# A change to a kernel

A Trainium2 kernel in raw Bass. Each change is traced through the code before it is run; then its result is given, and at the end why.

## The inputs

From the reference program:

~~~python
kernel_name = 'mk_gnn_preln_d1_gnn_r32_ac0c36'
~~~

The reference program's inputs, by name, type and shape:

~~~text
x: float32 [50000, 128]
src: int32 [50000]
dst: int32 [50000]
edge_attr_128: float32 [50000, 128]
L0_gnn_W1: float32 [256, 128]
L0_gnn_b1: float32 [128]
L0_gnn_W2: float32 [128, 128]
L0_gnn_b2: float32 [128]
L0_gnn_W3: float32 [128, 128]
L0_gnn_b3: float32 [128]
L0_gnn_ln_gamma: float32 [128]
L0_gnn_ln_beta: float32 [128]
~~~

## The kernel

This version passes the check below. Parts that the changes do not touch are left out, as marked.

~~~python
from contextlib import ExitStack
import concourse.bass as bass
from concourse import mybir
P = 128
ALU = mybir.AluOpType
ACT = mybir.ActivationFunctionType
AX_X = mybir.AxisListType.X
F32 = mybir.dt.float32
BF16 = mybir.dt.bfloat16
I32 = mybir.dt.int32
F32R = mybir.dt.float32r
ROWS = 4
GROUP = P * ROWS
WIN_QUADS = (22, 22, 22, 22, 20, 20)
WINS = len(WIN_QUADS)
WIDE = WIN_QUADS.count(WIN_QUADS[0])
QUADS = max(WIN_QUADS)
WIN_COLS = ROWS * QUADS
BLOCK = 4
EPS = 1e-5
UNROLL = 8
ACT_ROWS = 2
X_BUFS = 4
EDGE_BUFS = 4
OUT_BUFS = 4
PAIR = 2
KEEP = 8
LOOP_FROM = 6
LOAD_X_AHEAD = 5
LOAD_E_AHEAD = 4
GEN_COLS = 10
GEN_EDGE_BUFS = 4
class Turn:
    def __init__(self, g, phase=None, whole=None, general=False):
        self.g, self.phase, self.whole, self.general = g, phase, whole, general
    def ring(self, n):
        return 0 if self.general else self.phase % n
    def round(self, n):
        if self.general:
            return self.g
        return self.whole * (UNROLL // n) + self.phase // n
    def depth(self, n):
        return 1 if self.general else n
def wait_count(eng, sem, value):
    if isinstance(value, int) and value <= 0:
        return
    eng.wait_ge(sem, value)
def gnn_layer(nc, x, dst, edge, w1_dram, b1, w2, b2, w3, b3, gamma, beta, out):
    N, D = x.shape
    E = edge.shape[0]
    assert D == P and N % ROWS == 0 and E % BLOCK == 0
    GROUPS = -(-N // GROUP)
    LAST = GROUPS - 1
    LAST_BASE = N - GROUP
    LAST_SKIP = (LAST * GROUP - LAST_BASE) // ROWS
    DST_PARTS = 125
    RUN = E // DST_PARTS
    RUN_BLOCKS = RUN // BLOCK
    assert E % DST_PARTS == 0 and RUN % BLOCK == 0 and GROUPS <= P
    assert N <= 1 << 16 and RUN_BLOCKS <= P
    LAST_BLOCK = (E - P) // BLOCK
    SPAN = P // BLOCK
    assert sum(WIN_QUADS) == P and len(set(WIN_QUADS[WIDE:])) == 1 and (E - P) % BLOCK == 0
    FULL_BOUNDS = LAST * WINS
    LAST_FIRST = FULL_BOUNDS + 1
    BOUNDS = LAST_FIRST + WINS + 1
    WINDOWS = BOUNDS - 1
    TILES = -(-WINDOWS // P)
    TILE_ROWS = [min(P, WINDOWS - P * k) for k in range(TILES)]
    EARLY_TILES = 2
    EARLY = EARLY_TILES * P
    LATE = BOUNDS - EARLY
    assert EARLY < FULL_BOUNDS and max(EARLY, LATE) <= 512
    GEN_BATCHES = RUN // GEN_COLS
    assert RUN % GEN_COLS == 0 and GEN_BATCHES % GEN_EDGE_BUFS == 0
    LOOP_TURNS = (LAST - LOAD_X_AHEAD - LOOP_FROM) // UNROLL * UNROLL
    LOOP_TO = LOOP_FROM + LOOP_TURNS
    x_rows = x.rearrange("(q r) f -> q (r f)", r=ROWS)
    dst_runs = dst.rearrange("(q j) -> q j", j=RUN)
    edge_runs = edge.rearrange("(q j) f -> q (j f)", j=RUN)
    dst_flat = dst.rearrange("(e o) -> e o", o=1)
    with ExitStack() as ctx:
        def sb(name, shape, dt=F32):
            return ctx.enter_context(nc.sbuf_tensor(name, shape, dt))
        def ps(name, shape=(P, GROUP), dt=F32):
            return ctx.enter_context(nc.psum_tensor(name, list(shape), dt))
        def sem(name):
            return ctx.enter_context(nc.semaphore(name))
        w1 = sb("w1", [P, 2, P])
# ... lines 90 to 117 left out
        block_hi = sb("block_hi", [DST_PARTS, RUN_BLOCKS], BF16)
        block_lo = sb("block_lo", [DST_PARTS, RUN_BLOCKS], BF16)
        past_first = sb("past_first", [DST_PARTS, BOUNDS], BF16)
        run_pick = sb("run_pick", [DST_PARTS, BOUNDS], BF16)
# ... lines 122 to 129 left out
        faults_any = sb("faults_any", [1, 1])
# ... lines 131 to 163 left out
        h2_ps = ps("h2_ps")
        y_ps = [ps(f"y_ps{i}") for i in range(PAIR)]
# ... lines 166 to 174 left out
        s_ix = sem("index_steps")
# ... lines 176 to 208 left out
        s_biased = sem("y_ps_holds_b3")
        s_yps = sem("y_ps_ready")
        s_sq = sem("sum_sq_ready")
        s_std2 = sem("std2_ready")
        s_rstd2 = sem("rstd2_ready")
        s_scaled = sem("scaled_ready")
        s_out = sem("out_ready")
        s_ge = [sem(f"gen_edges_loaded{i}") for i in range(GEN_EDGE_BUFS)]
        s_ghot = sem("gen_hot_ready")
        s_gmm = sem("gen_batches_summed")
        s_grel = sem("gen_rel_steps")
        WEIGHT_LOADS = 9
        def all_turns(eng, turn):
            for i in range(-LOAD_E_AHEAD, LOOP_FROM):
                turn(lambda ahead, i=i: Turn(i + ahead, i + ahead, 0))
            with eng.Fori(0, LOOP_TURNS // UNROLL) as j:
                first = eng.snap(j * UNROLL)
                for u in range(UNROLL):
                    phase = LOOP_FROM + u
                    turn(lambda ahead, u=u, phase=phase: Turn(first + (phase + ahead), phase + ahead, j))
            for i in range(LOOP_TO, GROUPS + 4):
                turn(lambda ahead, i=i: Turn(i + ahead, i + ahead, 0))
        def there(t):
            return not isinstance(t.g, int) or 0 <= t.g < GROUPS
        def is_first(t):
            return isinstance(t.g, int) and t.g == 0
        def is_preloaded(t):
            return isinstance(t.g, int) and t.g < (1 if t.general else X_BUFS)
        def is_last(t):
            return isinstance(t.g, int) and t.g == LAST
        def kept(t):
            slot = t.g % KEEP if isinstance(t.g, int) else t.g & (KEEP - 1)
            if t.general:
                slot = 0
            return x_keep[:, bass.ds(slot, 1), :].rearrange("p o (r f) -> p (o r) f", r=ROWS)
        def add_kept(eng, t):
            eng.wait_ge(s_scaled, t.g + 1)
            eng.wait_ge(s_keep, t.g + 1)
            r = result[:, t.ring(OUT_BUFS), :, :]
            eng.tensor_tensor(r, r, kept(t), ALU.add).then_inc(s_out, 1)
        def store_result(eng, t, signal):
            skip = LAST_SKIP if is_last(t) else 0
            node = LAST_BASE + skip * ROWS if is_last(t) else t.g * GROUP
            eng.dma_start(out[bass.ds(node, GROUP - skip * ROWS), :].rearrange("(p r) f -> p (r f)", r=ROWS),
                          result[skip:P, t.ring(OUT_BUFS), :, :].rearrange("p r f -> p (r f)")) \
                .then_inc(signal, 16)
        def two_paths(eng, fast, general):
            eng.wait_ge(s_ix, IX_DONE)
            flag = eng.value_load(bad_i[0:1, 0:1], min_val=0, max_val=2 * P)
            with eng.If(flag < 1):
                fast()
            with eng.Else():
                general()
        def general_turns(eng, turn):
            turn(Turn(0, general=True))
            with eng.Fori(1, LAST) as g:
                turn(Turn(g, general=True))
            turn(Turn(LAST, general=True))
        IX_CLEAR = 1
        IX_PICK = (5, 7)
        IX_PAST = (8, 13)
        IX_ROWS = (10, 17)
        IX_STARTS = (12, 23)
        IX_FAULTS = 18
        IX_DONE = 20
        PREPARED = 2
        PARTS = (slice(0, EARLY), slice(EARLY, BOUNDS))
        TILE_PARTS = (range(0, EARLY_TILES), range(EARLY_TILES, TILES))
        block = ctx.enter_context(nc.Block())
        @block.sync
        def _(sp):
            sp.dma_start(dst_i[:, :], dst_runs).then_inc(s_dst, 16)
            with nc.allow_non_contiguous_dma("one first dst of each run"):
                sp.dma_start(next_i[0:DST_PARTS - 1, :], dst_runs[1:DST_PARTS, 0:1]).then_inc(s_next, 16)
            for tile, src in ((w1[:, 0, :], w1_dram[0:P, :]), (w1[:, 1, :], w1_dram[P:2 * P, :]),
                              (w2s[:, :], w2), (w3s[:, :], w3)):
                sp.dma_start(tile, src).then_inc(s_weights, 16)
            with nc.allow_non_contiguous_dma("a bias is a column"):
                for tile, src in ((b1c, b1), (b2c, b2)):
                    sp.dma_start(tile[:, :], src.rearrange("(p o) -> p o", o=1)).then_inc(s_weights, 16)
            for tile, src in ((b3_all, b3), (gamma_all, gamma), (beta_all, beta)):
                sp.dma_start(tile[:, :], bass.AP(src.tensor, 0, [[0, P], [1, P]])).then_inc(s_weights, 16)
            def is_hoisted(t):
                return isinstance(t.g, int) and t.g < EDGE_BUFS
            def load_windows(t):
                first = t.g * WINS
                _, starts = nc.values_load_multi_w_load_instructions(
                    start_i[0:1, bass.ds(first, WINS)], engines=[sp.engine],
                    min_val=0, max_val=E - P, skip_runtime_bounds_check_because="the index stage keeps starts within 0 and E - P")
                for w in range(WINS):
                    sp.dma_start(edges[:, t.ring(EDGE_BUFS), w, :], edge[bass.ds(starts[w], P), :]) \
                        .then_inc(s_e[t.ring(EDGE_BUFS)], 16)
            def load_edges(t):
                if not there(t) or is_hoisted(t):
                    return
                wait_count(sp, s_aggps, t.g - EDGE_BUFS + 1)
                load_windows(t)
            sp.wait_ge(s_ix, IX_STARTS[0])
            for g in range(EDGE_BUFS):
                load_windows(Turn(g, g, 0))
            def fast():
                def turn(at):
                    load_edges(at(LOAD_E_AHEAD))
                    if is_last(at(-2)):
                        sp.wait_ge(s_out, LAST + 1)
                        store_result(sp, at(-2), s_last_stored)
                        sp.wait_ge(s_last_stored, 16)
                sp.wait_ge(s_ix, IX_STARTS[1])
                all_turns(sp, turn)
            def general():
                for b in range(EDGE_BUFS):
                    sp.wait_ge(s_e[b], 16 * WINS)
                def turn(t):
                    with sp.Fori(0, GEN_BATCHES // GEN_EDGE_BUFS) as k:
                        for b in range(GEN_EDGE_BUFS):
                            sp.wait_ge(s_gmm, t.g * GEN_BATCHES + k * GEN_EDGE_BUFS + (b + 1))
                            sp.dma_start(gen_edges[:, b, :, :].rearrange("p c f -> p (c f)"),
                                         edge_runs[:, bass.ds((k * GEN_EDGE_BUFS + b) * GEN_COLS * P, GEN_COLS * P)]) \
                                .then_inc(s_ge[b], 16)
                general_turns(sp, turn)
            two_paths(sp, fast, general)
        @block.gpsimd
        def _(pool):
            groups = bound_row[:, 0:FULL_BOUNDS].rearrange("p (g w) -> p g w", w=WINS)
            wide, narrow = ROWS * WIN_QUADS[0], ROWS * WIN_QUADS[-1]
            pool.iota(groups[:, :, 0:WIDE], [[GROUP, LAST], [wide, WIDE]], base=0,
                      channel_multiplier=0, allow_small_or_imprecise_dtypes=True)
            pool.iota(groups[:, :, WIDE:WINS], [[GROUP, LAST], [narrow, WINS - WIDE]], base=WIDE * wide,
                      channel_multiplier=0, allow_small_or_imprecise_dtypes=True)
            pool.iota(bound_row[:, FULL_BOUNDS:LAST_FIRST], [[0, 1]], base=LAST * GROUP,
                      channel_multiplier=0, allow_small_or_imprecise_dtypes=True)
            pool.iota(bound_row[:, LAST_FIRST:LAST_FIRST + WIDE], [[wide, WIDE]], base=LAST_BASE,
                      channel_multiplier=0, allow_small_or_imprecise_dtypes=True)
            pool.iota(bound_row[:, LAST_FIRST + WIDE:BOUNDS], [[narrow, WINS - WIDE + 1]],
                      base=LAST_BASE + WIDE * wide,
                      channel_multiplier=0, allow_small_or_imprecise_dtypes=True).then_inc(s_iota, 1)
            for g in range(X_BUFS):
                pool.dma_start(x_in[:, g, :], x_rows[g * P:(g + 1) * P, :]).then_inc(s_x[g], 16)
# ... lines 347 to 352 left out
            pool.iota(group_node[:, :, :], [[1, ROWS], [ROWS, P]], base=0,
                      channel_multiplier=0, allow_small_or_imprecise_dtypes=True).then_inc(s_consts, 1)
            for part in range(2):
                pool.wait_ge(s_ix, IX_ROWS[part])
# ... lines 357 to 365 left out
            def wait_for_slot(t):
                if not there(t) or is_preloaded(t):
                    return
                wait_count(pool, s_hat, t.g - t.depth(X_BUFS) + 1)
                wait_count(pool, s_hat_act, t.g - t.depth(X_BUFS) + 1)
                wait_count(pool, s_keep, t.g - t.depth(X_BUFS) + 1)
            def load_x(t):
                if not there(t) or is_preloaded(t):
                    return
                row = LAST_BASE // ROWS if is_last(t) else t.g * P
                pool.dma_start(x_in[:, t.ring(X_BUFS), :], x_rows[bass.ds(row, P), :]) \
                    .then_inc(s_x[t.ring(X_BUFS)], 16)
            def wait_for_scaling(t):
                if not there(t):
                    return
                pool.wait_ge(s_nmean, t.g + 1)
            def keep_x(t):
                if not there(t):
                    return
                pool.wait_ge(s_x[t.ring(X_BUFS)], (t.round(X_BUFS) + 1) * 16)
                wait_count(pool, s_out, t.g - t.depth(KEEP) + 1)
                pool.tensor_tensor(kept(t), x_in[:, t.ring(X_BUFS), :].rearrange("p (r f) -> p r f", r=ROWS),
                                   beta_all[:, :].unsqueeze(1).to_broadcast([P, ROWS, P]), ALU.add) \
                    .then_inc(s_keep, 1)
            def store(t):
                pool.wait_ge(s_out, t.g + 1)
                store_result(pool, t, s_stored[t.ring(OUT_BUFS)])
            def add_and_store(t):
                if not there(t):
                    return
                add_kept(pool, t)
                store(t)
            def fast():
                def turn(at):
                    wait_for_slot(at(LOAD_X_AHEAD))
                    load_x(at(LOAD_X_AHEAD))
                    wait_for_scaling(at(2))
                    keep_x(at(3))
                    if not is_last(at(-2)):
                        add_and_store(at(-2))
                all_turns(pool, turn)
                for i in range(OUT_BUFS):
                    pool.wait_ge(s_stored[i], 16 * len(range(i, LAST, OUT_BUFS)))
            def general():
                def turn(t):
                    load_x(t)
                    keep_x(t)
                    add_and_store(t)
                general_turns(pool, turn)
                pool.wait_ge(s_stored[0], 16 * GROUPS)
            two_paths(pool, fast, general)
        @block.scalar
        def _(act):
# ... lines 419 to 433 left out
            act.wait_ge(s_prep, PREPARED)
            def std_x(t):
                if not there(t):
                    return
                act.wait_ge(s_var, t.g + 1)
                wait_count(act, s_rstd1, t.g - t.depth(PAIR) + 1)
                act.activation(std1[:, t.ring(PAIR), :], mean_var[:, t.ring(PAIR), :, 1], ACT.Sqrt,
                               bias=eps_col[:, :]).then_inc(s_std1, 1)
            def normalise_rows(t):
                if not there(t):
                    return
                act.wait_ge(s_nmean, t.g + 1)
                wait_count(act, s_xps, t.g - t.depth(PAIR) + 1)
                for r in range(ACT_ROWS):
                    last = act.activation(x_hat[:, t.ring(PAIR), r, :],
                                          x_in[:, t.ring(X_BUFS), r * P:(r + 1) * P], ACT.Identity,
                                          bias=neg_mean[:, t.ring(PAIR), r:r + 1],
                                          scale=rstd1[:, t.ring(PAIR), r:r + 1])
                last.then_inc(s_hat_act, 1)
            def relu_x(t):
                if not there(t):
                    return
                act.wait_ge(s_xps, t.g + 1)
                wait_count(act, s_h1ps, t.g - t.depth(PAIR) + 1)
                act.activation(x_hi[:, t.ring(PAIR), :], x_ps[t.ring(PAIR)][:, :], ACT.Relu).then_inc(s_xhi, 1)
            def copy_agg(t):
                if not there(t):
                    return
                act.wait_ge(s_aggps, t.g + 1)
                wait_count(act, s_h1ps, t.g - t.depth(PAIR) + 1)
                act.activation(agg_hi[:, t.ring(PAIR), :], agg_ps[t.ring(PAIR)][:, :], ACT.Copy).then_inc(s_agghi, 1)
            def relu_h1(t):
                if not there(t):
                    return
                act.wait_ge(s_h1ps, t.g + 1)
                wait_count(act, s_h2ps, t.g - t.depth(PAIR) + 1)
                act.activation(h1[:, t.ring(PAIR), :], h1_ps[:, :], ACT.Relu, bias=b1c[:, :]).then_inc(s_h1, 1)
            def relu_h2(t):
                if not there(t):
                    return
                act.wait_ge(s_h2ps, t.g + 1)
                wait_count(act, s_yps, t.g - t.depth(PAIR) + 1)
                act.activation(h2[:, t.ring(PAIR), :], h2_ps[:, :], ACT.Relu, bias=b2c[:, :]).then_inc(s_h2, 1)
            def place_b3(t):
                if not there(t):
                    return
                act.wait_ge(s_owned, 1 if is_first(t) else 2)
                wait_count(act, s_scaled, t.g - t.depth(PAIR) + 1)
                act.activation(y_ps[t.ring(PAIR)][:, :].rearrange("p (r f) -> p r f", r=ROWS),
                               b3c[:, :].unsqueeze(1).to_broadcast([P, ROWS, P]), ACT.Copy).then_inc(s_biased, 1)
            def sum_squares(t):
                if not there(t):
                    return
                act.wait_ge(s_yps, t.g + 1)
                for r in range(ROWS):
                    last = act.activation(squares[:, r, :], y_ps[t.ring(PAIR)][:, r * P:(r + 1) * P], ACT.Square,
                                          accum_out=sum_sq[:, t.ring(PAIR), r:r + 1])
                last.then_inc(s_sq, 1)
            def std_y(t):
                if not there(t):
                    return
                act.wait_ge(s_sq, t.g + 1)
                wait_count(act, s_rstd2, t.g - t.depth(PAIR) + 1)
                act.activation(std2[:, t.ring(PAIR), :], sum_sq[:, t.ring(PAIR), :], ACT.Sqrt,
                               bias=eps_col[:, :], scale=1.0 / D).then_inc(s_std2, 1)
            def fast():
                def turn(at):
                    ending = isinstance(at(0).g, int) and at(0).g >= LAST
                    if ending:
                        place_b3(at(-1))
                    sum_squares(at(-2))
                    std_y(at(-2))
                    relu_h1(at(0))
                    relu_x(at(1))
                    if not ending:
                        place_b3(at(-1))
                    copy_agg(at(1))
                    std_x(at(3))
                    normalise_rows(at(2))
                    relu_h2(at(0))
                all_turns(act, turn)
            def general():
                def turn(t):
                    for stage in (std_x, normalise_rows, relu_x, copy_agg, relu_h1, relu_h2, place_b3, sum_squares, std_y):
                        stage(t)
                general_turns(act, turn)
            two_paths(act, fast, general)
        @block.vector
        def _(dve):
            steps = [0]
            def step(ins):
                steps[0] += 1
                ins.then_inc(s_ix, 1)
                dve.wait_ge(s_ix, steps[0])
            dve.memset(ones_col[:, :], 1.0)
            dve.memset(ones_bf_col[:, :], 1.0)
            dve.memset(run_blocks_col[:, :], float(RUN_BLOCKS))
            dve.memset(faults[:, :], 0.0)
            dve.memset(eps_col[:, :], EPS)
            dve.memset(next_f[:, :], float(N))
            dve.memset(zeros[:, :], 0.0)
            step(dve.memset(zeros_bf[:, :], 0.0))
            assert steps[0] == IX_CLEAR
            dve.wait_ge(s_dst, 16)
            dve.wait_ge(s_next, 16)
            dve.tensor_copy(next_f[0:DST_PARTS - 1, :], next_i[0:DST_PARTS - 1, :])
            dve.tensor_copy(block_hi[:, :], dst_i[:, 0:RUN:BLOCK])
            dve.tensor_copy(first_f[:, :], dst_i[:, 0:1])
            step(dve.tensor_copy(dst_f[:, :], dst_i[:, :]))
            dve.tensor_tensor(block_lo[:, :], dst_f[:, 0:RUN:BLOCK], block_hi[:, :], ALU.subtract)
            step(dve.memset(first_f[0:1, :], -1.0))
            dve.wait_ge(s_iota, 1)
            for part in range(2):
# ... lines 547 to 551 left out
            def pass_blocks(part):
                cols = PARTS[part]
                dve.wait_ge(s_pick, part + 1)
                step(dve.tensor_tensor(past_block[:, cols], x_ps[part][0:RUN_BLOCKS, 0:cols.stop - cols.start],
                                       bound_row[0:RUN_BLOCKS, cols], ALU.is_lt))
                assert steps[0] == IX_PAST[part]
# ... lines 558 to 570 left out
            def find_first_blocks(part, counts):
                cols = PARTS[part]
                step(dve.tensor_scalar(start_f[:, cols], counts, -float(RUN_BLOCKS + 1), 0.0, ALU.add, ALU.max))
            def find_starts(to, of):
                return dve.tensor_scalar(start_i[:, to], start_f[:, of], float(LAST_BLOCK), float(BLOCK),
                                         ALU.min, ALU.mult)
# ... lines 577 to 579 left out
            dve.wait_ge(s_rank, 2)
            find_first_blocks(0, h1_ps[0:1, 0:EARLY])
            step(find_starts(slice(0, EARLY), slice(0, EARLY)))
            assert steps[0] == IX_STARTS[0]
            pass_blocks(1)
            dve.tensor_tensor(falls[:, RUN - 1:RUN], dst_f[:, RUN - 1:RUN], next_f[:, :], ALU.is_gt)
            step(dve.tensor_tensor(falls[:, 0:RUN - 1], dst_f[:, 0:RUN - 1], dst_f[:, 1:RUN], ALU.is_gt))
            step(dve.tensor_reduce(faults[0:DST_PARTS, TILES:TILES + 1], falls[:, :], AX_X, ALU.max))
            dve.wait_ge(s_rank, 3)
            find_rows(1, y_ps[1])
            ends = -(SPAN + RUN_BLOCKS + 0.5)
            dve.scalar_tensor_tensor(out=faults[:, 0:TILES - 1], in0=y_ps[1][:, TILES:2 * TILES - 1], scalar=ends,
                                     in1=row_f[:, 0:TILES - 1], op0=ALU.add, op1=ALU.is_gt)
            n = TILE_ROWS[TILES - 1]
            step(dve.scalar_tensor_tensor(out=faults[0:n, TILES - 1:TILES], in0=y_ps[1][0:n, 2 * TILES - 1:2 * TILES],
                                          scalar=ends, in1=row_f[0:n, TILES - 1:TILES], op0=ALU.add, op1=ALU.is_gt))
            assert steps[0] == IX_FAULTS
            dve.wait_ge(s_rank, 4)
            dve.wait_ge(s_faults, 1)
            step(dve.tensor_reduce(faults_any[:, :], agg_ps[1][0:1, 0:TILES + 1], AX_X, ALU.max))
            step(dve.tensor_copy(bad_i[:, :], faults_any[:, :]))
            assert steps[0] == IX_DONE
            find_first_blocks(1, h2_ps[0:1, 0:LATE])
            step(find_starts(slice(EARLY, FULL_BOUNDS), slice(EARLY, FULL_BOUNDS)))
            step(find_starts(slice(FULL_BOUNDS, GROUPS * WINS), slice(LAST_FIRST, WINDOWS)))
            assert steps[0] == IX_STARTS[1]
            dve.wait_ge(s_consts, 1)
            dve.wait_ge(s_bound, 1)
            def split_w1():
                dve.wait_ge(s_weights, 16 * WEIGHT_LOADS)
                dve.wait_ge(s_split, 1)
                dve.tensor_tensor(w1_lo[:, :, :], w1[:, :, :], w1_hi[:, :, :].bitcast(F32), ALU.subtract) \
                    .then_inc(s_split, 1)
            def subtract_bounds(k):
                n = TILE_ROWS[k]
                dve.wait_ge(s_win[k], 16)
                dve.tensor_scalar(dst_rel[0:n, k, :], dst_win[0:n, k, :], bound_col[0:n, k:k + 1], None,
                                  ALU.subtract).then_inc(s_rel, 1)
            def copy_first_located():
                dve.wait_ge(s_turned, 1)
                dve.tensor_copy(dst_loc[:, 0:P], y_ps[0][:, 0:P]).then_inc(s_loc, 1)
                dve.wait_ge(s_loc, 1)
            def copy_located():
                dve.wait_ge(s_turned, 2)
                dve.tensor_copy(dst_loc[:, P:FULL_BOUNDS], y_ps[1][:, 0:FULL_BOUNDS - P])
                dve.tensor_copy(dst_loc[:, FULL_BOUNDS:GROUPS * WINS], y_ps[1][:, LAST_FIRST - P:WINDOWS - P]) \
                    .then_inc(s_loc, 1)
            def x_rows_of(t):
                return x_in[:, t.ring(X_BUFS), :].rearrange("p (r f) -> p r f", r=ROWS)
            def x_stats(t):
                if not there(t):
                    return
                dve.wait_ge(s_x[t.ring(X_BUFS)], (t.round(X_BUFS) + 1) * 16)
                for r in range(ROWS):
                    last = dve.bn_stats(stats[:, t.ring(PAIR), r, :], x_rows_of(t)[:, r, :])
                last.then_inc(s_stats, 1)
                dve.wait_ge(s_stats, t.g + 1)
            def x_mean_var(t):
                if not there(t):
                    return
                for r in range(ROWS):
                    last = dve.bn_aggr(mean_var[:, t.ring(PAIR), r, :], stats[:, t.ring(PAIR), r, :])
                last.then_inc(s_var, 1)
            def reciprocal_x(t):
                if not there(t):
                    return
                dve.wait_ge(s_std1, t.g + 1)
                wait_count(dve, s_hat_act, t.g - t.depth(PAIR) + 1)
                dve.reciprocal(rstd1[:, t.ring(PAIR), :], std1[:, t.ring(PAIR), :]).then_inc(s_rstd1, 1)
            def negative_mean(t):
                if not there(t):
                    return
                dve.wait_ge(s_rstd1, t.g + 1)
                dve.scalar_tensor_tensor(out=neg_mean[:, t.ring(PAIR), :], in0=mean_var[:, t.ring(PAIR), 0:ACT_ROWS, 0],
                                         scalar=-1.0, in1=rstd1[:, t.ring(PAIR), 0:ACT_ROWS],
                                         op0=ALU.mult, op1=ALU.mult).then_inc(s_nmean, 1)
            def normalise(t):
                if not there(t):
                    return
                wait_count(dve, s_xps, t.g - t.depth(PAIR) + 1)
                for r in range(ACT_ROWS, ROWS):
                    last = dve.tensor_scalar(x_hat[:, t.ring(PAIR), r, :], x_rows_of(t)[:, r, :],
                                             mean_var[:, t.ring(PAIR), r, 0:1], rstd1[:, t.ring(PAIR), r:r + 1],
                                             ALU.subtract, ALU.mult)
                last.then_inc(s_hat, 1)
            def low_x(t):
                if not there(t):
                    return
                dve.wait_ge(s_xhi, t.g + 1)
                dve.scalar_tensor_tensor(out=x_lo[:, t.ring(PAIR), :], in0=x_ps[t.ring(PAIR)][:, :], scalar=0.0,
                                         in1=x_hi[:, t.ring(PAIR), :].bitcast(F32), op0=ALU.max,
                                         op1=ALU.subtract).then_inc(s_xlo, 1)
            def low_agg(t):
                if not there(t):
                    return
                dve.wait_ge(s_agghi, t.g + 1)
                dve.tensor_tensor(agg_lo[:, t.ring(PAIR), :], agg_ps[t.ring(PAIR)][:, :],
                                  agg_hi[:, t.ring(PAIR), :].bitcast(F32), ALU.subtract).then_inc(s_agglo, 1)
            def make_one_hot(t):
                if not there(t):
                    return
                wait_count(dve, s_aggps, t.g - PAIR + 1)
                dve.tensor_tensor(
                    one_hot[:, t.ring(PAIR), :, :],
                    local_node[:, :, :].rearrange("p r c -> p (r c)").unsqueeze(1).to_broadcast([P, WINS, WIN_COLS]),
                    dst_loc[:, bass.ds(t.g * WINS, WINS)].unsqueeze(2).to_broadcast([P, WINS, WIN_COLS]),
                    ALU.is_equal).then_inc(s_hot, 1)
            def reciprocal_y(t):
                if not there(t):
                    return
                dve.wait_ge(s_std2, t.g + 1)
                dve.reciprocal(rstd2[:, t.ring(PAIR), :], std2[:, t.ring(PAIR), :]).then_inc(s_rstd2, 1)
            def scale_y(t):
                if not there(t):
                    return
                dve.wait_ge(s_rstd2, t.g + 1)
                wait_count(dve, s_stored[t.ring(OUT_BUFS)], t.round(OUT_BUFS) * 16)
                for r in range(ROWS):
                    last = dve.scalar_tensor_tensor(
                        out=result[:, t.ring(OUT_BUFS), r, :], in0=y_ps[t.ring(PAIR)][:, r * P:(r + 1) * P],
                        scalar=rstd2[:, t.ring(PAIR), r:r + 1], in1=gamma_all[:, :], op0=ALU.mult, op1=ALU.mult)
                last.then_inc(s_scaled, 1)
            def fast():
                def turn(at):
                    if is_first(at(-1)):
                        copy_located()
                    if not is_first(at(2)):
                        x_stats(at(3))
                    reciprocal_x(at(2))
                    if not is_first(at(2)):
                        x_mean_var(at(3))
                    if is_first(at(3)):
                        subtract_bounds(0)
                    reciprocal_y(at(-2))
                    negative_mean(at(2))
                    scale_y(at(-2))
                    low_x(at(1))
                    low_agg(at(1))
                    normalise(at(2))
                    if is_first(at(2)):
                        x_stats(at(3))
                        x_mean_var(at(3))
                        copy_first_located()
                    make_one_hot(at(2))
                    if is_first(at(2)):
                        split_w1()
                    if is_first(at(1)):
                        for k in range(1, TILES):
                            subtract_bounds(k)
                    if is_last(at(-2)):
                        dve.wait_ge(s_out, LAST)
                        add_kept(dve, at(-2))
                all_turns(dve, turn)
            def general():
                split_w1()
                dve.tensor_copy(gen_rel[:, :], dst_f[:, :]).then_inc(s_grel, 1)
                def turn(t):
                    x_stats(t)
                    dve.memset(faults_any[:, :], 0.0)
                    x_mean_var(t)
                    reciprocal_x(t)
                    negative_mean(t)
                    normalise(t)
                    low_x(t)
                    dve.wait_ge(s_prep, PREPARED)
                    dve.wait_ge(s_grel, t.g + 1)
                    if is_last(t):
                        dve.tensor_scalar(gen_rel[:, :], gen_rel[:, :], float(LAST * GROUP - LAST_BASE), None,
                                          ALU.add).then_inc(s_grel, 1)
                        dve.wait_ge(s_grel, LAST + 2)
                    with dve.Fori(0, GEN_BATCHES // PAIR) as k:
                        for b in range(PAIR):
                            dve.wait_ge(s_gmm, t.g * GEN_BATCHES + k * PAIR + (b + GEN_EDGE_BUFS - PAIR + 1))
                            for c in range(GEN_COLS):
                                last = dve.tensor_scalar(
                                    gen_hot[:, b, c, :], group_node[:, :, :].rearrange("p r q -> p (r q)"),
                                    gen_rel[:, bass.ds((k * PAIR + b) * GEN_COLS + c, 1)], None, ALU.is_equal)
                            last.then_inc(s_ghot, 1)
                    if not is_last(t):
                        dve.wait_ge(s_ghot, (t.g + 1) * GEN_BATCHES)
                        dve.tensor_scalar(gen_rel[:, :], gen_rel[:, :], -float(GROUP), None,
                                          ALU.add).then_inc(s_grel, 1)
                    low_agg(t)
                    reciprocal_y(t)
                    scale_y(t)
                general_turns(dve, turn)
            two_paths(dve, fast, general)
        @block.tensor
        def _(pe):
# ... lines 769 to 774 left out
            for part in range(2):
                cols = PARTS[part]
                pick = x_ps[part][0:RUN_BLOCKS, 0:cols.stop - cols.start]
                pe.wait_ge(s_ix, IX_PICK[part])
                pe.matmul(pick, block_hi[:, :], run_pick[:, cols], start=True, stop=False)
                pe.matmul(pick, block_lo[:, :], run_pick[:, cols], start=False, stop=True).then_inc(s_pick, 1)
            def rank_rows(counts, tiles, ahead):
                for at, k in enumerate(tiles):
                    n, cols = TILE_ROWS[k], slice(k * P + ahead, k * P + ahead + TILE_ROWS[k])
                    pe.matmul(counts[0:n, at:at + 1], past_first[:, cols], run_blocks_col[0:DST_PARTS, :],
                              start=True, stop=False)
                    last = pe.matmul(counts[0:n, at:at + 1], past_block[:, cols], ones_bf_col[0:RUN_BLOCKS, :],
                                     start=False, stop=True)
                return last
            def rank_along(counts, part):
                cols = PARTS[part]
                row = counts[0:1, 0:cols.stop - cols.start]
                pe.matmul(row, run_blocks_col[0:DST_PARTS, :], past_first[:, cols], start=True, stop=False)
                pe.matmul(row, ones_bf_col[0:RUN_BLOCKS, :], past_block[:, cols], start=False, stop=True) \
                    .then_inc(s_rank, 1)
            pe.wait_ge(s_ix, IX_PAST[0])
            rank_rows(agg_ps[0], TILE_PARTS[0], 0).then_inc(s_rank, 1)
            rank_along(h1_ps, 0)
            pe.wait_ge(s_ix, IX_PAST[1])
            rank_rows(y_ps[1], TILE_PARTS[1], 0)
            rank_rows(y_ps[1][:, TILES:2 * TILES], range(TILES), 1).then_inc(s_rank, 1)
            rank_along(h2_ps, 1)
            pe.wait_ge(s_ix, IX_FAULTS)
            pe.wait_ge(s_bound, 1)
            pe.matmul(agg_ps[1][0:1, 0:TILES + 1], ones_col[:, :], faults[:, :], start=True, stop=True) \
                .then_inc(s_faults, 1)
            pe.wait_ge(s_consts, 1)
            def keep_clock_up(products):
                for _ in range(products):
                    pe.matmul(h2_ps[0:RUN_BLOCKS, 0:LATE], block_hi[:, :], run_pick[:, PARTS[1]], start=True, stop=True)
            def wait_for_weights():
                pe.wait_ge(s_prep, PREPARED)
                pe.wait_ge(s_split, 2)
                pe.wait_ge(s_weights, 16 * WEIGHT_LOADS)
            def turn_dst(tiles, y):
                for k in tiles:
                    n = TILE_ROWS[k]
                    pe.wait_ge(s_rel, k + 1)
                    at = (k - tiles.start) * P
                    last = pe.transpose(y[:, at:at + n], dst_rel[0:n, k, :], ident[0:n, 0:n])
                last.then_inc(s_turned, 1)
            def own_y_ps(i):
                pe.matmul(y_ps[i][:, :], zeros_bf[:, 0:P], zeros_bf[:, :], start=True, stop=True).then_inc(s_owned, 1)
            def turn_x(t):
                if not there(t):
                    return
                pe.wait_ge(s_hat, t.g + 1)
                pe.wait_ge(s_hat_act, t.g + 1)
                wait_count(pe, s_xlo, t.g - t.depth(PAIR) + 1)
                for r in range(ROWS):
                    last = pe.transpose(x_ps[t.ring(PAIR)][:, r * P:(r + 1) * P], x_hat[:, t.ring(PAIR), r, :],
                                        ident[:, :])
                last.then_inc(s_xps, 1)
            def sum_windows(t):
                if not there(t):
                    return
                pe.wait_ge(s_hot, t.g + 1)
                pe.wait_ge(s_e[t.ring(EDGE_BUFS)], (t.round(EDGE_BUFS) + 1) * (16 * WINS))
                wait_count(pe, s_agglo, t.g - PAIR + 1)
                sums = agg_ps[t.ring(PAIR)][:, :].rearrange("p (r q) -> p r q", r=ROWS)
# ... lines 840 to 846 left out
            def layer1(t):
                if not there(t):
                    return
                pe.wait_ge(s_xlo, t.g + 1)
                pe.wait_ge(s_agglo, t.g + 1)
                wait_count(pe, s_h1, t.g)
                for k, (hi, lo) in enumerate(((x_hi, x_lo), (agg_hi, agg_lo))):
                    pe.matmul(h1_ps[:, :], w1_hi[:, k, :], lo[:, t.ring(PAIR), :], start=(k == 0), stop=False)
                    pe.matmul(h1_ps[:, :], w1_hi[:, k, :], hi[:, t.ring(PAIR), :], start=False, stop=False)
                    last = pe.matmul(h1_ps[:, :], w1_lo[:, k, :], hi[:, t.ring(PAIR), :], start=False, stop=(k == 1))
                last.then_inc(s_h1ps, 1)
            def layer2(t):
                if not there(t):
                    return
                pe.wait_ge(s_h1, t.g + 1)
                wait_count(pe, s_h2, t.g)
                pe.matmul(h2_ps[:, :], w2s[:, :], h1[:, t.ring(PAIR), :], start=True, stop=True).then_inc(s_h2ps, 1)
            def layer3(t):
                if not there(t):
                    return
                pe.wait_ge(s_h2, t.g + 1)
                pe.wait_ge(s_biased, t.g + 1)
                y = y_ps[t.ring(PAIR)]
                for r in range(ROWS):
                    last = pe.matmul(y[:, r * P:(r + 1) * P], h2[:, t.ring(PAIR), r * P:(r + 1) * P], w3c[:, :],
                                     start=False, stop=(r == ROWS - 1), skip_group_check=True)
                last.then_inc(s_yps, 1)
            def fast():
                turn_dst(range(0, 1), y_ps[0])
                keep_clock_up(12)
                def turn(at):
                    if is_first(at(0)):
                        wait_for_weights()
                    layer1(at(0))
                    turn_x(at(1))
                    sum_windows(at(1))
                    if is_last(at(0)):
                        layer3(at(-1))
                        layer2(at(0))
                    else:
                        layer2(at(0))
                        layer3(at(-1))
                    if is_first(at(1)):
                        pe.wait_ge(s_loc, 1)
                        own_y_ps(0)
                    if is_first(at(0)):
                        turn_dst(range(1, TILES), y_ps[1])
                    if is_first(at(-1)):
                        pe.wait_ge(s_loc, 2)
                        own_y_ps(1)
                all_turns(pe, turn)
            def general():
                wait_for_weights()
                own_y_ps(0)
                own_y_ps(1)
                pe.sem_inc(s_gmm, GEN_EDGE_BUFS)
                def sum_all(t):
                    wait_count(pe, s_agglo, t.g)
                    pe.matmul(agg_ps[0][:, :], zeros[:, 0:P], zeros[:, :], start=True, stop=False)
                    with pe.Fori(0, GEN_BATCHES // GEN_EDGE_BUFS) as k:
                        for b in range(GEN_EDGE_BUFS):
                            nth = pe.snap(t.g * (GEN_BATCHES // GEN_EDGE_BUFS) + k)
                            pe.wait_ge(s_ge[b], (nth + 1) * 16)
                            pe.wait_ge(s_ghot, nth * GEN_EDGE_BUFS + b + 1)
                            for c in range(GEN_COLS):
                                last = pe.matmul(agg_ps[0][:, :], gen_edges[:, b, c, :], gen_hot[:, b % PAIR, c, :],
                                                 start=False, stop=False)
                            last.then_inc(s_gmm, 1)
                    pe.matmul(agg_ps[0][:, :], zeros[:, 0:P], zeros[:, :], start=False, stop=True) \
                        .then_inc(s_aggps, 1)
                def turn(t):
                    for stage in (turn_x, sum_all, layer1, layer2, layer3):
                        stage(t)
                general_turns(pe, turn)
            two_paths(pe, fast, general)
_INS = ["x", "dst", "edge_attr_128", "L0_gnn_W1", "L0_gnn_b1", "L0_gnn_W2", "L0_gnn_b2", "L0_gnn_W3", "L0_gnn_b3",
        "L0_gnn_ln_gamma", "L0_gnn_ln_beta"]
def kernel(**inputs):
    import numpy as _np
    import concourse.bacc as _bacc
    from concourse import mybir as _mybir
    from concourse.bass_utils import run_bass_kernel_spmd as _run
    nc = _bacc.Bacc("TRN2", target_bir_lowering=False, num_devices=1)
    arrays, args = {}, []
    for name in _INS:
        a = _np.ascontiguousarray(inputs[name])
        arrays[f"in_{name}_dram"] = a
        args.append(nc.dram_tensor(f"in_{name}_dram", a.shape, _mybir.dt.from_np(a.dtype), kind="ExternalInput").ap())
    shape = _np.shape(inputs["x"])
    args.append(nc.dram_tensor("out_0_dram", shape, _mybir.dt.from_np(_np.dtype("float32")),
# ... lines 937 to 941 left out
~~~

## The check

Each version is built for the chip and then run in the instruction-level simulator with its race detector on. The run must end, and the outputs must be finite and agree with the reference within bounds. A version can fail by a data race, a semaphore race, a deadlock, NaN or inf, wrong values, a read of memory that it has not written, or a refusal by the build. The simulator fills memory that was never written with NaN and refuses most reads of bytes that still belong to an earlier tile.

## Change 1, to the kernel above

~~~diff
--- before.py
+++ after.py
@@ -18,27 +18,23 @@
 WIN_COLS = ROWS * QUADS
 BLOCK = 4
 EPS = 1e-5
-UNROLL = 8
 ACT_ROWS = 2
 X_BUFS = 4
 EDGE_BUFS = 4
 OUT_BUFS = 4
 PAIR = 2
 KEEP = 8
-LOOP_FROM = 6
 LOAD_X_AHEAD = 5
 LOAD_E_AHEAD = 4
 GEN_COLS = 10
 GEN_EDGE_BUFS = 4
 class Turn:
-    def __init__(self, g, phase=None, whole=None, general=False):
-        self.g, self.phase, self.whole, self.general = g, phase, whole, general
+    def __init__(self, g, general=False):
+        self.g, self.general = g, general
     def ring(self, n):
-        return 0 if self.general else self.phase % n
+        return 0 if self.general else self.g % n
     def round(self, n):
-        if self.general:
-            return self.g
-        return self.whole * (UNROLL // n) + self.phase // n
+        return self.g if self.general else self.g // n
     def depth(self, n):
         return 1 if self.general else n
 def wait_count(eng, sem, value):
@@ -73,8 +69,6 @@
     assert EARLY < FULL_BOUNDS and max(EARLY, LATE) <= 512
     GEN_BATCHES = RUN // GEN_COLS
     assert RUN % GEN_COLS == 0 and GEN_BATCHES % GEN_EDGE_BUFS == 0
-    LOOP_TURNS = (LAST - LOAD_X_AHEAD - LOOP_FROM) // UNROLL * UNROLL
-    LOOP_TO = LOOP_FROM + LOOP_TURNS
     x_rows = x.rearrange("(q r) f -> q (r f)", r=ROWS)
     dst_runs = dst.rearrange("(q j) -> q j", j=RUN)
     edge_runs = edge.rearrange("(q j) f -> q (j f)", j=RUN)
@@ -218,16 +212,9 @@
         s_gmm = sem("gen_batches_summed")
         s_grel = sem("gen_rel_steps")
         WEIGHT_LOADS = 9
-        def all_turns(eng, turn):
-            for i in range(-LOAD_E_AHEAD, LOOP_FROM):
-                turn(lambda ahead, i=i: Turn(i + ahead, i + ahead, 0))
-            with eng.Fori(0, LOOP_TURNS // UNROLL) as j:
-                first = eng.snap(j * UNROLL)
-                for u in range(UNROLL):
-                    phase = LOOP_FROM + u
-                    turn(lambda ahead, u=u, phase=phase: Turn(first + (phase + ahead), phase + ahead, j))
-            for i in range(LOOP_TO, GROUPS + 4):
-                turn(lambda ahead, i=i: Turn(i + ahead, i + ahead, 0))
+        def all_turns(turn):
+            for i in range(-LOAD_E_AHEAD, GROUPS + 4):
+                turn(lambda ahead, i=i: Turn(i + ahead))
         def there(t):
             return not isinstance(t.g, int) or 0 <= t.g < GROUPS
         def is_first(t):
@@ -305,7 +292,7 @@
                 load_windows(t)
             sp.wait_ge(s_ix, IX_STARTS[0])
             for g in range(EDGE_BUFS):
-                load_windows(Turn(g, g, 0))
+                load_windows(Turn(g))
             def fast():
                 def turn(at):
                     load_edges(at(LOAD_E_AHEAD))
@@ -314,7 +301,7 @@
                         store_result(sp, at(-2), s_last_stored)
                         sp.wait_ge(s_last_stored, 16)
                 sp.wait_ge(s_ix, IX_STARTS[1])
-                all_turns(sp, turn)
+                all_turns(turn)
             def general():
                 for b in range(EDGE_BUFS):
                     sp.wait_ge(s_e[b], 16 * WINS)
@@ -403,7 +390,7 @@
                     keep_x(at(3))
                     if not is_last(at(-2)):
                         add_and_store(at(-2))
-                all_turns(pool, turn)
+                all_turns(turn)
                 for i in range(OUT_BUFS):
                     pool.wait_ge(s_stored[i], 16 * len(range(i, LAST, OUT_BUFS)))
             def general():
@@ -499,7 +486,7 @@
             def fast():
                 def turn(at):
                     ending = isinstance(at(0).g, int) and at(0).g >= LAST
-                    if ending:
+                    if is_last(at(0)):
                         place_b3(at(-1))
                     sum_squares(at(-2))
                     std_y(at(-2))
@@ -508,10 +495,16 @@
                     if not ending:
                         place_b3(at(-1))
                     copy_agg(at(1))
-                    std_x(at(3))
-                    normalise_rows(at(2))
+                    if is_first(at(2)):
+                        normalise_rows(at(2))
+                        std_x(at(3))
+                    else:
+                        std_x(at(3))
+                        normalise_rows(at(2))
+                    if is_last(at(0)):
+                        place_b3(at(0))
                     relu_h2(at(0))
-                all_turns(act, turn)
+                all_turns(turn)
             def general():
                 def turn(t):
                     for stage in (std_x, normalise_rows, relu_x, copy_agg, relu_h1, relu_h2, place_b3, sum_squares, std_y):
@@ -599,10 +592,11 @@
             step(dve.tensor_reduce(faults_any[:, :], agg_ps[1][0:1, 0:TILES + 1], AX_X, ALU.max))
             step(dve.tensor_copy(bad_i[:, :], faults_any[:, :]))
             assert steps[0] == IX_DONE
+            def find_late_starts():
+                step(find_starts(slice(EARLY, FULL_BOUNDS), slice(EARLY, FULL_BOUNDS)))
+                step(find_starts(slice(FULL_BOUNDS, GROUPS * WINS), slice(LAST_FIRST, WINDOWS)))
+                assert steps[0] == IX_STARTS[1]
             find_first_blocks(1, h2_ps[0:1, 0:LATE])
-            step(find_starts(slice(EARLY, FULL_BOUNDS), slice(EARLY, FULL_BOUNDS)))
-            step(find_starts(slice(FULL_BOUNDS, GROUPS * WINS), slice(LAST_FIRST, WINDOWS)))
-            assert steps[0] == IX_STARTS[1]
             dve.wait_ge(s_consts, 1)
             dve.wait_ge(s_bound, 1)
             def split_w1():
@@ -699,14 +693,16 @@
                         out=result[:, t.ring(OUT_BUFS), r, :], in0=y_ps[t.ring(PAIR)][:, r * P:(r + 1) * P],
                         scalar=rstd2[:, t.ring(PAIR), r:r + 1], in1=gamma_all[:, :], op0=ALU.mult, op1=ALU.mult)
                 last.then_inc(s_scaled, 1)
+            x_stats(Turn(0))
+            x_mean_var(Turn(0))
             def fast():
                 def turn(at):
                     if is_first(at(-1)):
                         copy_located()
-                    if not is_first(at(2)):
+                    if not is_first(at(2)) and not is_first(at(3)):
                         x_stats(at(3))
                     reciprocal_x(at(2))
-                    if not is_first(at(2)):
+                    if not is_first(at(2)) and not is_first(at(3)):
                         x_mean_var(at(3))
                     if is_first(at(3)):
                         subtract_bounds(0)
@@ -717,26 +713,28 @@
                     low_agg(at(1))
                     normalise(at(2))
                     if is_first(at(2)):
-                        x_stats(at(3))
-                        x_mean_var(at(3))
                         copy_first_located()
                     make_one_hot(at(2))
                     if is_first(at(2)):
+                        x_stats(at(3))
+                        x_mean_var(at(3))
                         split_w1()
                     if is_first(at(1)):
                         for k in range(1, TILES):
                             subtract_bounds(k)
+                        find_late_starts()
                     if is_last(at(-2)):
                         dve.wait_ge(s_out, LAST)
                         add_kept(dve, at(-2))
-                all_turns(dve, turn)
+                all_turns(turn)
             def general():
                 split_w1()
                 dve.tensor_copy(gen_rel[:, :], dst_f[:, :]).then_inc(s_grel, 1)
                 def turn(t):
-                    x_stats(t)
-                    dve.memset(faults_any[:, :], 0.0)
-                    x_mean_var(t)
+                    if not is_first(t):
+                        x_stats(t)
+                        dve.memset(faults_any[:, :], 0.0)
+                        x_mean_var(t)
                     reciprocal_x(t)
                     negative_mean(t)
                     normalise(t)
@@ -872,8 +870,9 @@
                                      start=False, stop=(r == ROWS - 1), skip_group_check=True)
                 last.then_inc(s_yps, 1)
             def fast():
+                keep_clock_up(5)
                 turn_dst(range(0, 1), y_ps[0])
-                keep_clock_up(12)
+                keep_clock_up(3)
                 def turn(at):
                     if is_first(at(0)):
                         wait_for_weights()
@@ -894,7 +893,7 @@
                     if is_first(at(-1)):
                         pe.wait_ge(s_loc, 2)
                         own_y_ps(1)
-                all_turns(pe, turn)
+                all_turns(turn)
             def general():
                 wait_for_weights()
                 own_y_ps(0)
~~~

### Trace

1. The hunks in order.
- Constants and `Turn`: `UNROLL`, `LOOP_FROM`, `phase` and `whole` go; `ring` becomes `self.g % n` and `round` becomes `self.g // n`.
- `LOOP_TURNS` and `LOOP_TO` go.
- `all_turns(turn)` is a plain Python range from -4 to GROUPS+3, with no `Fori`.
- sync and gpsimd: call sites only.
- scalar: `place_b3(LAST)` moves from turn LAST+1 to turn LAST, and `std_x(1)` and `normalise_rows(0)` swap in the turn with `is_first(at(2))`.
- vector, index stage: `find_late_starts` takes the two `find_starts` steps (s_ix 22, 23; start_i) away from before `two_paths`.
- vector, turns: stats of group 0 move ahead of `two_paths`; stats of group 1 move behind `make_one_hot`; `find_late_starts` is called at turn -1; the general path skips stats for group 0.
- tensor: `keep_clock_up(12)` after `turn_dst` becomes 5 before it and 3 after; these write h2_ps.

2. Ring and round values. For g=0: ring 0, round 0. For g=5 with n=4: ring 1, round 1, so `s_x[1]` must reach 32, which is its preload plus one reload. Group LAST uses LAST % 4 and LAST // 4. The old loop form gave the same, because UNROLL is a multiple of 4 and of 2. Negative g arises, for example `at(-2)` at turn -4, but each stage returns at `if not there(t)` before `ring` is used. `store_result` on sync is behind `is_last`. The arithmetic holds.

3. Does the full unroll alter any wait? `wait_count` skips values of zero or less, and now every g is an integer. `make_one_hot(0)` has -1 and skips; g=2 waits `s_aggps` 1. `scale_y` for g below 4 has round 0 and skips, which is right for an unused result slot. Nothing changes in meaning.

4. Stats of group 0. `x_stats(Turn(0))` waits `s_x[0]` 16, met by the pool preload that is issued in the preamble. It increments `s_stats` to 1 and waits 1, then `x_mean_var` takes `s_var` to 1. The fast path excludes group 0 with `not is_first(at(3))` at turn -3, and group 1 runs at turn -2 in its own branch. The general path excludes group 0 with `if not is_first(t)`, so neither path counts twice. The general `Turn(0)` uses ring 0, the same slot.

5. ACT order at turn -2: `normalise_rows(0)` waits `s_nmean` 1. DVE turn -2 does `reciprocal_x(0)` after `s_std1` 1, which ACT gives in turn -3 from `s_var` 1; then `negative_mean(0)`. ACT then reaches `std_x(1)`, waiting `s_var` 2. Before giving that, DVE passes `copy_first_located` (`s_turned` 1), `make_one_hot(0)`, and `x_stats(1)`. `s_turned` 1 comes from PE after `s_rel` 1, incremented by DVE in turn -3. `split_w1` comes after the stats. No cycle here.

6. `place_b3` at the end. Turn LAST places LAST-1 first, then LAST after `s_scaled` reaches LAST-1, meaning group LAST-2 is scaled. DVE does that in turn LAST from `s_std2`, which ACT gave earlier in the same turn by `std_y(at(-2))`. DVE's preceding turn needs `s_xhi` and `s_agghi` of LAST, both given by ACT in turn LAST-1. Turn LAST+1 is `ending`, and `is_last(at(0))` is false, so no second placement happens. `s_biased` ends at LAST+1. PE's `layer3(LAST)` waits that value. Closed.

7. `find_late_starts`. IX_DONE is 20; `find_first_blocks(1, ...)` is step 21, and the moved steps are 22 and 23. The call occurs once, at turn -1, so the assert on 23 holds. sync's fast path waits `IX_STARTS[1]` = 23 before any `load_edges`; the hoisted groups 0 to 3 use 24 windows, all below EARLY = 256. DVE up to turn -1 needs no edges of groups 4 and up, nor does PE's `sum_windows(0)`. So sync is delayed, not deadlocked. The general path never waits 23. start_f for the late part is written at step 21, and `step` waits for it.

8. `keep_clock_up(5)` at the head of PE's `fast`. Its matmuls write `h2_ps[0:RUN_BLOCKS, 0:LATE]` with `start=True`. Who else still uses h2_ps then? `rank_along(h2_ps, 1)` filled row 0 with the late ranks, and DVE reads them in `find_first_blocks(1, h2_ps[0:1, 0:LATE])`. That read is step 21, issued after `step(dve.tensor_copy(bad_i...))`, which brings s_ix to 20.

9. What holds PE back? After `s_faults`, PE waits `s_consts` 1, signalled by the pool with no regard to DVE's step 21. Then `two_paths` waits `eng.wait_ge(s_ix, IX_DONE)`, value 20, loads the flag and enters `fast`. The next engine instruction is the first matmul into h2_ps. No wait for 21 exists. Previously `turn_dst` came first with `pe.wait_ge(s_rel, k + 1)`, and `s_rel` 1 is incremented by `subtract_bounds(0)`, behind steps 21 to 23 in DVE's stream with their waits. That wait ordered the read before the write. Now it comes only after five products.

10. Could the left-out lines close it? The DVE lines from the s_ix 20 step to `find_first_blocks(1, ...)` and the PE lines from `s_faults` to `fast` are all printed. The left-out PE lines precede the picks. Nothing there can express "step 21 done". Both engines are released at s_ix 20: DVE reads h2_ps partition 0, PE writes partitions 0 to RUN_BLOCKS-1 of the same bank. The Trainium skill's PSUM page says a TensorE write and a VectorE read in one bank and quadrant at once is a collision, and that nothing in hardware arbitrates. The bytes overlap as well: partition 0, columns 0 to LATE-1.

11. Would timing hide it? PE has a value load and a branch to do, so DVE may well read first. A race detector judges by order of semaphores, and none exists on any schedule. If the write did win, late starts would be wrong values; that is a later consequence.

12. The remaining `keep_clock_up(3)` follows `turn_dst`, so `s_rel` 1 orders it. `layer2(0)` comes much later. The operands block_hi and run_pick are read only.

13. Weighing: the unroll, the moved statistics, the bias placement and the late starts all close. One fault remains: the five products write h2_ps while DVE's step 21 read is unordered with them. It is present in the fast path on every schedule. The forecast is a data race on h2_ps.

Verdict before the run: it fails with a data race (chance of passing: 4 in 100).

### Result

The version failed with a data race.

~~~text
PsumBankConflict: PSUM bank conflict (core 0): PE WRITE(h2_ps) and the earlier DVE READ(h2_ps) both use PSUM bank 5, partitions 0-31, and nothing orders them: the earlier instruction is DVE instruction #36 and engine PE is only synchronized with DVE instructions through #35.
Prior Instruction I-9031 : DVE TensorScalarPtr wait:S[index_steps]>=20 out=[dt.float32@start_f_set+256:[[590, 1], [1, 334]]] in=[dt.float32@h2_ps_set:[[512, 1], [1, 334]], -101, 0] op0=AluOpType.add reverse0=False op1=AluOpType.max reverse1=False apply_transpose=False is_tensor_scalar_addr=False is_scalar_tensor_tensor=False is_tensor_tensor_scan=False negate_second_output=False  update:S[index_steps]++1
Current Instruction I-12844 :  PE Matmult out=[dt.float32@h2_ps_set:[[512, 100], [1, 334]]] in=[dt.bfloat16@run_pick_set+256:[[590, 125], [1, 334]], dt.bfloat16@block_hi_set:[[100, 125], [1, 100]]] start_tensor_calc=True stop_tensor_calc=True tile_size=(128, 128) tile_position=(0, 0) 
~~~

## Trying a fix

Step 9 found it: DVE instruction #36, `find_first_blocks(1, ...)`, reads `h2_ps` in PSUM bank 5; `keep_clock_up(5)` writes there with PE ordered only through #35. A wait for `IX_DONE + 1` supplies the missing order and delays only the fast path.

~~~diff
--- before.py
+++ after.py
@@ -871,4 +871,5 @@
                 last.then_inc(s_yps, 1)
             def fast():
+                pe.wait_ge(s_ix, IX_DONE + 1)
                 keep_clock_up(5)
                 turn_dst(range(0, 1), y_ps[0])
~~~

`find_first_blocks` brings `s_ix` to 21 on completion, so all five products follow its read. It needs only `s_rank` 4, already given by PE, so the wait adds no cycle. Steps 22 and 23 come after 21 and cannot disturb the count. The main risk is a second fault in the moved statistics or the last `place_b3`, hidden because the first run stopped early; their printed waits appear to close. Chance of passing: 89 in 100.

The patched version passed the check.

The run confirms that PE's wait for `s_ix` 21 orders the five products after the `h2_ps` read; the patched version was not run on a chip. The patch cures the race, giving up only those products' overlap with that read. Putting them behind `turn_dst` would also order them, but undo that line. The forecast's "needs only `s_rank` 4" is false: DVE waits for `s_faults` 1 too, which PE also gives earlier.

## Why change 1 failed

The deciding rule, that a PE write and a DVE read in one bank and quadrant need an order, stands in the message and in the Trainium skill's PSUM page. Before the change, the `s_rel` wait in `turn_dst` protected the read. A chip is exposed too: that page describes a hardware error and wrong read data on overlap, and a write landing first would replace the late ranks. How often they overlap: not run.

The trace in hindsight. The forecast was right, by the right cause; steps 8 and 9 decided it. Two statements in step 10 are false: that the left-out PE lines precede the picks, and that the PE lines from `s_faults` to `fast` are all printed. Lines 840 to 846, in the body of `sum_windows`, are left out between `s_faults` and `fast`. The conclusion of step 10 stands, because `sum_windows` is only defined there and is first called in `turn`, after the five products. The words "now every g is an integer" in step 3 hold for the fast path only: `general_turns` still passes the loop's `g`. The result bears out step 11: the message names the DVE read as the earlier access, and the checker still objects, because no wait orders the two. The patched version keeps the unroll, moved statistics, bias placement and late starts, and leaves the products where the change put them, so its pass agrees with steps 2 to 7 for the fast path, in the simulator and with all hunks together.

To carry over. When a matmul is moved ahead of a PE instruction that carries a semaphore wait, list the earlier VectorE and ScalarE accesses to the PSUM bank and quadrants that it writes. Check that PE still first passes a wait for each access's own completion, or for something ordered after it; a wait for the step before it is not enough.
